# A change to a kernel

A Trainium2 kernel in raw Bass for eight cores. Each change is traced through the code before it is run; then its result is given, and at the end why.

## The inputs

From the reference program:

~~~python
kernel_name = 'mk_macaron_d1_jaxref_1024_e9ab5f'
~~~

The reference program's inputs, by name, type and shape, before any split over the cores:

~~~text
L0_attn_x: float32 [4, 4096, 1024]
L0_attn_A_log: float32 [128]
L0_attn_B_w: float32 [128, 1024]
L0_attn_B_b: float32 [128]
L0_attn_C_w: float32 [1024, 128]
L0_attn_C_b: float32 [1024]
L0_attn_norm_g: float32 [1024]
L0_attn_norm_b: float32 [1024]
L0_attn_ff1_w: float32 [512, 1536]
L0_attn_ff1_b: float32 [512]
L0_attn_ff2_w: float32 [512, 1536]
L0_attn_ff2_b: float32 [512]
L0_attn_ta_w: float32 [512, 1536]
L0_attn_ta_b: float32 [512]
L0_attn_tb_w: float32 [512, 1536]
L0_attn_tb_b: float32 [512]
L0_attn_out_w: float32 [1024, 512]
L0_attn_out_b: float32 [1024]
L0_ffn_w1: float32 [4096, 1024]
L0_ffn_conv_w: float32 [4096, 1, 3]
L0_ffn_conv_b: float32 [4096]
L0_ffn_w2: float32 [1024, 4096]
~~~

## The kernel

This version passes the check below. Parts that the changes do not touch are left out, as marked.

~~~python
import numpy as np
import concourse.bass as bass
import concourse.mybir as mybir
from concourse.bass_utils import run_bass_kernel_spmd
F32 = mybir.dt.float32
BF16 = mybir.dt.bfloat16
FP16 = mybir.dt.float16
FP8 = mybir.dt.float8e4
I32 = mybir.dt.int32
U8 = mybir.dt.uint8
AF = mybir.ActivationFunctionType
ALU = mybir.AluOpType
AX = mybir.AxisListType
ds = bass.ds
P = 128
S = 4096
D = 1024
DC = 8
HD = 4096
HC = 32
NS = 128
H = 512
KC = 4
LN_EPS = 1e-05
MAGIC = 1.5 * 2.0 ** 23
QOFF = 1536.0
LN1E8 = 18.420680743952367
XROWS = 2304
WLEN = 2176
YR = 48
T = 256
NG1, NG2 = 18, 17
NT1, NT2 = 9, 8
CN = 228
CL = 9
CW = 17
SJC = 230
ROUND_SLOT = {16: 0, 18: 1, 23: 2, 24: 3, 27: 4, 28: 5, 30: 6, 31: 7}
class Rows:
    def __init__(self, sp, i):
        self.group = sp.alloc_register()
        self.res = sp.alloc_register()
        sp.reg_mov(self.group, i * (4 * XROWS * D))
        sp.reg_mov(self.res, i * (4 * XROWS * D) + 4 * D)
        top = (2 * XROWS - P) * D * 4
        self.group_at = bass.RuntimeValue.of_register_unchecked(self.group, min_val=0, max_val=top)
        self.res_at = bass.RuntimeValue.of_register_unchecked(self.res, min_val=0, max_val=top)
def build_nc():
    nc = bass.Bass('TRN2', target_bir_lowering=False)
    dve, act, pe, pool, sp = nc.vector, nc.scalar, nc.tensor, nc.gpsimd, nc.sync
    def ext(name, shape, dt=F32):
        return nc.dram_tensor(name, shape, dt, kind='ExternalInput').ap()
    xall = ext('xall', [2 * XROWS * D])
    xbytes = xall.tensor.bitcast(U8)
# ... lines 55 to 69 left out
    obr = ext('obr', [1, D])
    ident = ext('ident', [P, P])
    pcore = ext('pcore', [P, 8])
    basebuf = nc.dram_tensor('basebuf', [XROWS, D], F32, kind='Internal').ap()
    x2buf = nc.dram_tensor('x2buf', [WLEN, D], F32, kind='Internal').ap()
    out = nc.dram_tensor('out', [2048, D], F32, kind='ExternalOutput').ap()
    size = {F32: 4, BF16: 2, FP16: 2, FP8: 1, I32: 4}
    top = [0]
    def at(name, offset, shape, dt=F32):
        n = size[dt]
        for k in shape[1:]:
            n *= k
        top[0] = max(top[0], offset + n)
        return nc.alloc_sbuf_tensor_at(name, shape, dt, offset=offset)
    O = 16512
# ... lines 85 to 88 left out
    RAW = O
    YB = O
    y = at('y', O, [P, YR, T])
    O += YR * T * 4
    QB = O
    q = at('q', O, [P, 3, HC, P], FP16)
    O += 3 * HC * P * 2
    XQT = O
# ... lines 97 to 100 left out
    xg = []
# ... lines 102 to 104 left out
    xqb = at('xqb', O, [P, D], BF16)
    O += D * 2
    x1t = []
# ... lines 108 to 110 left out
    MB = O
    M = at('M', O, [P, 4, T])
# ... lines 113 to 119 left out
    E = O
# ... lines 121 to 128 left out
    hC = at('hC', E, [P, KC, CN * CL], BF16)
    ow = at('ow', E + 16640, [P, KC, D], BF16)
    obhl = at('obhl', E + 24832, [P, D], BF16)
    Wp = at('Wp', E + 27200, [P, 1536], BF16)
    ab_ = {1: at('ab1', E + 23104, [P, 4, T]), 2: at('ab2', E + 26880, [P, 4, T])}
    O = E + 26880 + 4096
    raw = [at('raw0', W2Q + 16384, [P, HD])]
    for i in range(7):
        raw.append(at(f'raw{i + 1}', RAW + i * 16384, [P, HD]))
    Wh = at('Wh', YB, [P, KC, 1536], BF16)
    tbS1 = at('tbS1', YB + 12288, [P, 2, H])
    taS = at('taS', XQT, [P, KC, H])
    tbS0 = at('tbS0', XQT + 8192, [P, 2, H])
    wt = at('wt', YB + 16384, [P, WLEN])
    st_ = at('states', YB + 16384 + 8704, [P, WLEN + 4])
    sJ = at('sJ', YB + 16384 + 8704 + 8736, [P, CL, SJC], BF16)
    GB = YB + 16384 + 8704 + 8736 + 4160
    gate = [[at(f'gate{i}{j}', GB + (3 * j + i) * 928, [P, CN]) for j in range(2)] for i in range(3)]
    mixd = [at(f'mixd{j}', GB + 5568 + j * 928, [P, CN]) for j in range(2)]
    mixu = [at(f'mixu{j}', GB + 5568 + 1856 + j * 928, [P, CN]) for j in range(2)]
    assert GB + 5568 + 3712 <= YB + YR * T * 4
    hcur = [at(f'hcur{j}', MB + j * 1824, [P, KC, CN], BF16) for j in range(2)]
    def small(name, cols, dt=F32):
        nonlocal O
        t = at(name, O, [P, cols], dt)
        O += (cols * size[dt] + 31) // 32 * 32
        return t
    negc = small('negc', P, FP16)
    sel = small('sel', P, BF16)
# ... lines 158 to 176 left out
    cmag = small('cmag', 1)
    qoff = small('qoff', 1)
    chalf = small('chalf', 2)
# ... lines 180 to 183 left out
    m2h = small('m2h', 1)
    amx = small('amx', 2)
    ysc = small('ysc', 2)
    yrr = small('yrr', 2)
    scol = small('scol', 6)
    pbn = small('pbn', 12)
    pmv = small('pmv', 4)
    pco = small('pco', 4)
    ptm = small('ptm', 2)
    pam = small('pam', 1)
    psc = small('psc', 4)
    mbn = small('mbn', 12)
    mmv = small('mmv', 4)
    mve = small('mve', 2)
    mtm = small('mtm', 2)
    mrk = small('mrk', 4)
    mnm = small('mnm', 4)
# ... lines 201 to 205 left out
    bank = [nc.alloc_psum_tensor(f'bank{i}', [P, 512], F32) for i in range(8)]
    pA = bank[0:4]
    pB = bank[4:6]
    pT = bank[6]
    pM = bank[7]
    pTb = pT[:].bitcast(BF16)
    sem = nc.alloc_semaphore
# ... lines 213 to 233 left out
    pstat_part = sem('pstat_part')
    pstat_done = sem('pstat_done')
    pcoef_part = sem('pcoef_part')
    pcoef_done = sem('pcoef_done')
    xc_done = sem('xc_done')
    pamax_done = sem('pamax_done')
    pax = sem('pax')
    rnd_done = sem('rnd_done')
    xq_done = sem('xq_done')
    pT_done = sem('pT_done')
# ... lines 244 to 255 left out
    wp_done = sem('wp_done')
    op_done = sem('op_done')
    opadd_done = sem('opadd_done')
    xg_in = [sem('xg_in0'), sem('xg_in1')]
    xr_in = [sem('xr_in0'), sem('xr_in1')]
    st_out = [sem('st_out0'), sem('st_out1')]
    x2_out = [sem('x2_out0'), sem('x2_out1')]
    wx_in = sem('wx_in')
    whx_in = sem('whx_in')
    whta_in = sem('whta_in')
    whtb_in = [sem('whtb_in0'), sem('whtb_in1')]
    iota_done = sem('iota_done')
    exp_done = sem('exp_done')
    ssm = sem('ssm')
# ... lines 270 to 294 left out
    ob_in = sem('ob_in')
    ob_split = sem('ob_split')
    SMALL = 7
    SHIFT = -MAGIC
# ... lines 299 to 316 left out
    def weights_pool():
        pool.dma_start(CwT[:], Cwi.rearrange('(c p) n -> p c n', p=P)).then_inc(cw_in, 16)
    def weights_pe():
        pe.wait_ge(setup, 1)
        pe.transpose(pM[:, 0:P], lnb[:], idf[:]).then_inc(setup_pe, 1)
        pe.wait_ge(wmean, 1)
        pe.matmul(pM[:, 0:1], ones[:], tot[:], start=True, stop=True).then_inc(wmean_mm, 1)
        pe.wait_ge(bw_in, 16)
        pe.wait_ge(small_in, 16 * SMALL)
# ... lines 326 to 330 left out
        pe.wait_ge(setup, 3)
        pe.matmul(pM[:, 0:1], ones[:], tot[:], start=True, stop=True).then_inc(wmean_mm, 1)
    def weights_act():
        act.wait_ge(early_in, 48)
        act.activation(acol[:], lna[:], AF.Sigmoid).then_inc(setup_act, 1)
        act.wait_ge(setup_act, 1)
        act.activation(lna[:], acol[:], AF.Ln).then_inc(setup_act, 1)
        for c in range(16):
            act.wait_ge(wmean, 4 if c < 8 else 8)
            act.activation(raw[c % 8][:], raw[c % 8][:], AF.Identity, bias=cmag[:], scale=rw[:, c // 8:c // 8 + 1]).then_inc(wscaled, 1)
    def weights_dve():
        dve.memset(negc[:], -QOFF)
# ... lines 343 to 355 left out
        dve.wait_ge(setup_pe, 1)
        dve.tensor_reduce(lnmx[:], pM[:, 0:P], AX.X, ALU.max).then_inc(need_part, 1)
        dve.wait_ge(need_part, 1)
        dve.tensor_scalar(need[:], lnmx[:], 1921.0, -104.0, ALU.mult, ALU.is_gt).then_inc(need_part, 1)
# ... lines 360 to 364 left out
        for w in range(2):
            for c in range(8):
                dve.wait_ge(w_in[c], 16 * (w + 1))
                dve.tensor_reduce(asum[:, c:c + 1], raw[c][:], AX.X, ALU.add, apply_absolute_value=True).then_inc(absum, 1)
            dve.wait_ge(absum, 8 * (w + 1))
            dve.tensor_reduce(tot[:], asum[:], AX.X, ALU.add).then_inc(wmean, 1)
            dve.wait_ge(wmean_mm, w + 1)
            dve.tensor_scalar(mw[:, w:w + 1], pM[:, 0:1], 1.0 / (HD * D), 1e-05, ALU.mult, ALU.max).then_inc(wmean, 1)
            dve.wait_ge(wmean, 4 * w + 2)
            dve.reciprocal(rw[:, w:w + 1], mw[:, w:w + 1]).then_inc(wmean, 1)
            if w == 0:
                dve.wait_ge(small_in, 16 * SMALL)
                dve.tensor_scalar(convws[:], convws[:], mw[:, 0:1], None, ALU.mult).then_inc(wmean, 1)
                dve.tensor_copy(cbb[:], cbs[:])
                dve.wait_ge(bw_in, 16)
                for c in range(DC):
                    dve.tensor_scalar(Bwp[:, c, :], bwt32[:, c, :], gcol[:, c:c + 1], None, ALU.mult)
                dve.wait_ge(setup_pe, 2)
                dve.tensor_tensor(bbc[:], pM[:, 0:1], bbs[:], ALU.add).then_inc(setup, 1)
            else:
                dve.tensor_scalar(m2h[:], mw[:, 1:2], 0.5, None, ALU.mult).then_inc(wmean, 1)
            for c in range(8):
                n = 8 * w + c + 1
                dve.wait_ge(wscaled, n)
                dve.tensor_scalar(raw[c][:], raw[c][:], MAGIC + 1.0, MAGIC - 1.0, ALU.min, ALU.max).then_inc(wclip, 1)
                dve.wait_ge(wclip, n)
                if w == 0:
                    dve.tensor_scalar(w1q[:, c, :], raw[c][:], SHIFT, None, ALU.add, saturate=False).then_inc(wq_done, 1)
                else:
                    dve.tensor_scalar(w2q[:, 4 * c:4 * c + 4, :], raw[c][:].rearrange('p (k d) -> p k d', k=4), SHIFT, None,
                                      ALU.add, saturate=False).then_inc(wq_done, 1)
    NT = {1: NT1, 2: NT2}
    NG = {1: NG1, 2: NG2}
    def width(ph, j):
        return 128 if ph == 1 and j == 8 else T
    def halves(ph, t):
        return width(ph, t) // P
    def rows(ph, g):
        return 2 if ph == 2 and g == 16 else P
    def yslots(n, w):
        s0 = n % YR
        return y[:, s0:s0 + 4, 0:w]
    def x_load(ph, xw, g):
        if not 0 <= g < NG[ph]:
            return
        if g >= 2:
            sp.wait_ge(xq_done, g - 1)
        if ph == 1:
            sp.dma_start(xg[g % 2][:].bitcast(U8), bass.AP(xbytes, xw.group_at, [[4 * D, P], [1, 4 * D]])).then_inc(xg_in[g % 2], 16)
            sp.reg_add(xw.group, xw.group, 4 * P * D)
        else:
            n = rows(2, g)
            sp.dma_start(xg[g % 2][0:n, :], basebuf[126 + P * g:126 + P * g + n, :]).then_inc(xg_in[g % 2], 16)
    def x2_store(g):
        n = rows(2, g)
        sp.wait_ge(opadd_done, 2 * g + 2)
        sp.dma_start(x2buf[P * g:P * g + n, :], xg[g % 2][0:n, :]).then_inc(x2_out[g % 2], 16)
    def res_load(ph, xw, m):
        if m >= 2:
            sp.wait_ge(st_out[m % 2], 16 * (m // 2))
        if ph == 1:
            sp.dma_start(x1t[m % 2][:].bitcast(U8), bass.AP(xbytes, xw.res_at, [[4 * D, P], [1, 4 * D]])).then_inc(xr_in[m % 2], 16)
            sp.reg_add(xw.res, xw.res, 4 * P * D)
        else:
            sp.wait_ge(x2_out[m % 2], 16 * (m // 2 + 1))
            sp.wait_ge(x2_out[(m + 1) % 2], 16 * ((m + 1) // 2 + 1))
            sp.dma_start(x1t[m % 2][:], x2buf[P * m + 1:P * m + 1 + P, :]).then_inc(xr_in[m % 2], 16)
    def row_store(ph, m):
        if ph == 1:
            sp.wait_ge(base_done, m + 1)
            sp.dma_start(basebuf[P * m:P * m + P, :], x1t[m % 2][:]).then_inc(st_out[m % 2], 16)
        else:
            sp.wait_ge(evac_done, 2 * m + 2)
            sp.dma_start(out[P * m:P * m + P, :], x1t[m % 2][:]).then_inc(st_out[m % 2], 16)
    def ffn_sp(ph, xw):
        nt, ng = NT[ph], NG[ph]
        nm = 17 if ph == 1 else 16
        for gg in (0, 2):
            x_load(ph, xw, gg)
            x_load(ph, xw, gg + 1)
            if ph == 2:
                x2_store(gg)
                x2_store(gg + 1)
        x_load(ph, xw, 4)
        for j in range(nt + 3):
            if 0 <= 2 * (j - 3) + 1 < nm and j >= 3:
                row_store(ph, 2 * (j - 3) + 1)
            if 0 <= 2 * (j - 2) + 1 < nm and j >= 2:
                res_load(ph, xw, 2 * (j - 2) + 1)
            x_load(ph, xw, 2 * j + 5)
            if ph == 2 and 2 * j + 4 < ng:
                x2_store(2 * j + 4)
            if j >= 2 and 2 * (j - 2) < nm:
                row_store(ph, 2 * (j - 2))
            x_load(ph, xw, 2 * j + 6)
            if ph == 2 and 2 * j + 5 < ng:
                x2_store(2 * j + 5)
            if j >= 1 and 2 * (j - 1) < nm:
                res_load(ph, xw, 2 * (j - 1))
        sp.wait_ge(st_out[0], 16 * ((nm + 1) // 2))
        sp.wait_ge(st_out[1], 16 * (nm // 2))
    def ffn_pe(ph):
        nt, ng = NT[ph], NG[ph]
        n_p = n_m = 0
        pm_sem, pm_val = None, 0
        def turn_x(g):
            nonlocal n_p
            n = rows(ph, g)
            pe.wait_ge(xq_done, g + 1)
            if n_p:
                pe.wait_ge(xqT_done, n_p)
            if n_m:
                pe.wait_ge(xnT_done, n_m)
            for c in range(DC):
                tr = pe.transpose(pTb[:, c * P:c * P + n], xqb[0:n, c * P:(c + 1) * P], idb[0:n, 0:n])
            tr.then_inc(pT_done, 1)
            n_p += 1
        def turn_xn(m):
            nonlocal n_m
            pe.wait_ge(xn_done, m + 1)
            if n_p:
                pe.wait_ge(xqT_done, n_p)
            if n_m:
                pe.wait_ge(xnT_done, n_m)
            for c in range(DC):
                tr = pe.transpose(pTb[:, c * P:(c + 1) * P], xn[:, c * P:(c + 1) * P], idb[:])
            tr.then_inc(mT_done, 1)
            n_m += 1
        def project_b(m):
            nonlocal pm_sem, pm_val
            pe.wait_ge(xnT_done, m + 1)
            if pm_val:
                pe.wait_ge(pm_sem, pm_val)
            for c in range(DC):
                mm = pe.matmul(pM[:, 0:P], Bwp[:, c, :], xnT[:, c, :], start=c == 0, stop=c == DC - 1)
            mm.then_inc(bproj_done, 1)
            pm_sem, pm_val = bsb_done, m + 1
        def project_out(g, h):
            nonlocal pm_sem, pm_val
            n = rows(2, g)
            if g == 0 and h == 0:
                pe.wait_ge(hc_done, CL)
                pe.wait_ge(ow_in, 16)
                pe.wait_ge(ob_split, 4)
            if pm_val:
                pe.wait_ge(pm_sem, pm_val)
            for b in range(KC):
                pe.matmul(pM[0:n, :], hC[:, b, P * g:P * g + n], ow[:, b, 512 * h:512 * h + 512], start=b == 0, stop=False)
            pe.matmul(pM[0:n, :], sel[:, 0:n], obhl[:, 512 * h:512 * h + 512], start=False, stop=True).then_inc(op_done, 1)
            pm_sem, pm_val = opadd_done, 2 * g + h + 1
        for gg in (0, 2):
            if ph == 2:
                project_out(gg, 0)
                project_out(gg, 1)
                project_out(gg + 1, 0)
                project_out(gg + 1, 1)
            turn_x(gg)
            turn_x(gg + 1)
        for j in range(nt + 2):
            tw = width(ph, j)
            t = j - 2
            for k in range(HC):
                if j < nt:
                    n = HC * j + k
# ... lines 529 to 542 left out
                if 0 <= t and i < 2 * halves(ph, t):
# ... lines 544 to 555 left out
                    if k % 8 == 7:
                        pe.matmul(pB[e % 2][:], negc[:], S2[:, 512 * h:512 * h + 512], start=False, stop=True).then_inc(b_done, 1)
                if ph == 2 and k == 1 and 2 * j + 4 < ng:
                    project_out(2 * j + 4, 0)
# ... lines 560 to 563 left out
                if k == 8 and 1 <= j <= nt:
                    pe.wait_ge(fold_done, j)
                    if pm_val:
                        pe.wait_ge(pm_sem, pm_val)
                    for g in range(halves(ph, j - 1)):
                        tr = pe.transpose(pM[:, g * P:(g + 1) * P], rep[:, g, :], idf[:])
# ... lines 570 to 586 left out
                if k == 23 and ph == 1 and 1 <= j <= 8:
# ... lines 588 to 590 left out
                    if pm_val:
                        pe.wait_ge(pm_sem, pm_val)
                    for c in range(DC):
                        pe.matmul(pM[:, 0:256], CwT[:, c, :], wtmp[:, c, :], start=c == 0, stop=c == DC - 1)
# ... lines 595 to 603 left out
                    project_b(2 * (j - 2))
    def ffn_act(ph):
        nt, ng = NT[ph], NG[ph]
        def round_x(g):
            act.wait_ge(pamax_done, g + 1)
            n = rows(ph, g)
            act.activation(xg[g % 2][0:n, :], xg[g % 2][0:n, :], AF.Identity, bias=cmag[0:n, :],
                           scale=psc[0:n, 2 * (g % 2) + 1:2 * (g % 2) + 2]).then_inc(rnd_done, 1)
        def place_x(g):
            act.wait_ge(pT_done, g + 1)
            n = rows(ph, g)
            src = pTb.rearrange('p (c t) -> p c t', t=P)
            t, c0 = g // 2, P * (g % 2)
            if g % 2 == 1:
                act.activation(xqT[t % 3][:, :, c0:c0 + n], src[:, :, 0:n], AF.Identity).then_inc(xqT_done, 1)
            else:
                if t < nt:
                    act.activation(xqT[t % 3][:, :, c0:c0 + n], src[:, :, 0:n], AF.Identity)
                if t >= 1:
                    w = width(ph, t - 1)
                    ev = act.activation(xqT[(t - 1) % 3][:, :, w:w + 2], src[:, :, 0:2], AF.Identity)
                    ev.then_inc(xqT_done, 1)
                else:
                    act.activation(xqT[2][:, 0:1, 0:2], src[:, 0:1, 0:2], AF.Identity).then_inc(xqT_done, 1)
        def silu(t, b):
            act.wait_ge(conv_done, HC * t + 4 * b + 4)
            v = yslots(HC * t + 4 * b, width(ph, t))
            act.activation(v, v, AF.Silu).then_inc(silu_done, 1)
        def absolute(t, b):
            act.wait_ge(silu_done, 8 * t + b + 1)
            if b == 0:
                if t:
                    act.wait_ge(fold_done, t)
            else:
                if 7 * t + b - 1:
                    act.wait_ge(max_done, 7 * t + b - 1)
            w = width(ph, t)
            dst = ab_[ph] if b else M
            act.activation(dst[:, :, 0:w], yslots(HC * t + 4 * b, w), AF.Abs).then_inc(abs_done, 1)
        def round_y(t, b):
            act.wait_ge(scaled_done, 8 * t + b + 1)
            if t >= 1:
                act.wait_ge(b_done, 4 * (t - 1) + 2)
            w = width(ph, t)
            src = yslots(HC * t + 4 * b, w).rearrange('p k (g t) -> p k g t', t=P)
            step = 1 + t % 2
            dst = q[:, 0:(w // P - 1) * step + 1:step, 4 * b:4 * b + 4, :].rearrange('p g k t -> p k g t')
            act.activation(dst, src, AF.Identity, bias=qoff[:]).then_inc(round_done, 1)
        def place_xn(m):
            act.wait_ge(mT_done, m + 1)
            if m >= 1:
                act.wait_ge(bproj_done, m)
            act.activation(xnT[:].rearrange('p c t -> p (c t)'), pTb, AF.Identity).then_inc(xnT_done, 1)
        def keep_b(m):
            act.wait_ge(bproj_done, m + 1)
            act.activation(Bsb[:, P * m:P * m + P], pM[:, 0:P], AF.Identity, bias=bbc[:]).then_inc(bsb_done, 1)
        for gg in (0, 2):
            round_x(gg)
            round_x(gg + 1)
            place_x(gg)
            place_x(gg + 1)
        for j in range(nt + 3):
            tw = width(ph, j)
            for k in range(HC):
                if k in ROUND_SLOT and 1 <= j <= nt:
                    round_y(j - 1, ROUND_SLOT[k])
                if j < nt:
# ... lines 671 to 674 left out
                    act.activation(y[:, n % YR, 0:tw], pA[n % 4][:, 1:tw + 1], AF.Identity, bias=convbs[:, k:k + 1],
                                   scale=convws[:, 3 * k + 1:3 * k + 2]).then_inc(tap_done, 1)
                if k == 1 and ph == 1 and j == 1:
                    for h in range(2):
                        act.wait_ge(s2_mm, 1)
                        act.activation(S2[:, 512 * h:512 * h + 512], pB[h][:], AF.Identity).then_inc(s2_done, 1)
                if k == 1 and ph == 1 and j >= 3 and 2 * (j - 3) < 17:
                    keep_b(2 * (j - 3))
# ... lines 683 to 694 left out
                if k == 13 and 1 <= j <= nt:
# ... lines 696 to 698 left out
                    w = width(ph, j - 1)
                    act.activation(Rb[:, 0:w], pM[:, 0:w], AF.Identity).then_inc(rb_done, 1)
                if k == 15 and 2 * j + 4 < ng:
                    round_x(2 * j + 4)
# ... lines 703 to 710 left out
    def ffn_dve(ph):
        nt, ng = NT[ph], NG[ph]
        n_st = n_pa = n_ms = n_yc = 0
        def add_out(g, h):
            n = rows(2, g)
            dve.wait_ge(op_done, 2 * g + h + 1)
            if h == 0:
                dve.wait_ge(xg_in[g % 2], 16 * (g // 2 + 1))
            v = xg[g % 2][0:n, 512 * h:512 * h + 512]
            dve.tensor_tensor(v, pM[0:n, :], v, ALU.add).then_inc(opadd_done, 1)
        def stat_x(g):
            nonlocal n_st
            n = rows(ph, g)
            if ph == 1:
                dve.wait_ge(xg_in[g % 2], 16 * (g // 2 + 1))
            else:
                dve.wait_ge(opadd_done, 2 * g + 2)
            if g >= 2:
                dve.wait_ge(pcoef_done, g - 1)
            if g:
                dve.wait_ge(pstat_done, g)
            dve.bn_stats(pbn[0:n, 0:6], xg[g % 2][0:n, 0:512])
            dve.bn_stats(pbn[0:n, 6:12], xg[g % 2][0:n, 512:1024]).then_inc(pstat_part, 1)
            n_st += 1
            dve.wait_ge(pstat_part, n_st)
            dve.bn_aggr(pmv[0:n, 2 * (g % 2):2 * (g % 2) + 2], pbn[0:n, :]).then_inc(pstat_done, 1)
        def amax_x(g):
            nonlocal n_pa
            n = rows(ph, g)
            a = 2 * (g % 2)
            dve.wait_ge(xc_done, g + 1)
            if g >= 2:
                dve.wait_ge(xq_done, g - 1)
            dve.tensor_reduce(pam[0:n, :], xg[g % 2][0:n, :], AX.X, ALU.max, apply_absolute_value=True).then_inc(pax, 1)
            n_pa += 1
            dve.wait_ge(pax, n_pa)
            dve.tensor_scalar(psc[0:n, a:a + 1], pam[0:n, :], 1e-05, 1.0 / 127.0, ALU.max, ALU.mult).then_inc(pax, 1)
            n_pa += 1
            dve.wait_ge(pax, n_pa)
            if ph == 2 and g in (0, 16):
                dve.reciprocal(psc[0:n, a + 1:a + 2], psc[0:n, a:a + 1]).then_inc(pax, 1)
                n_pa += 1
                dve.wait_ge(pax, n_pa)
                col = 2 if g == 0 else 3
                dve.tensor_tensor(psc[0:n, a:a + 1], psc[0:n, a:a + 1], pcs[0:n, col:col + 1], ALU.mult).then_inc(pamax_done, 1)
            else:
                dve.reciprocal(psc[0:n, a + 1:a + 2], psc[0:n, a:a + 1]).then_inc(pamax_done, 1)
        def take_max(t, b):
            dve.wait_ge(abs_done, 8 * t + b + 1)
            if b >= 2:
                dve.wait_ge(max_done, 7 * t + b - 1)
            w = width(ph, t)
            dve.tensor_tensor(M[:, :, 0:w], M[:, :, 0:w], ab_[ph][:, :, 0:w], ALU.max).then_inc(max_done, 1)
        def fold(t):
            w = width(ph, t)
            dve.wait_ge(max_done, 7 * t + 7)
            dve.tensor_tensor(M[:, 0:2, 0:w], M[:, 0:2, 0:w], M[:, 2:4, 0:w], ALU.max).then_inc(fold_half, 1)
            dve.wait_ge(fold_half, t + 1)
            if t:
                dve.wait_ge(repT_done, t)
            dve.tensor_tensor(rep[:].rearrange('p g t -> p (g t)')[:, 0:w], M[:, 0, 0:w], M[:, 1, 0:w], ALU.max).then_inc(fold_done, 1)
        def y_scale(t):
            nonlocal n_yc
# ... lines 774 to 776 left out
            if t:
                dve.wait_ge(rep_done, t)
            dve.tensor_reduce(amx[:, 0:ng_], pM[:, 0:ng_ * P].rearrange('p (g t) -> p g t', t=P), AX.X, ALU.max).then_inc(ychain, 1)
            n_yc += 1
            dve.wait_ge(ychain, n_yc)
            dve.tensor_scalar(ysc[:, 0:ng_], amx[:, 0:ng_], 1e-05, 1.0 / 127.0, ALU.max, ALU.mult).then_inc(ychain, 1)
            n_yc += 1
            dve.wait_ge(ychain, n_yc)
# ... lines 785 to 789 left out
        def evacuate(t, i):
            e = 4 * t + i
            g, h = i // 2, i % 2
            m = 2 * t + g
            dve.wait_ge(b_done, e + 1)
            dve.wait_ge(rep_done, t + 1)
            if h == 0:
                dve.wait_ge(xr_in[m % 2], 16 * (m // 2 + 1))
            v = x1t[m % 2][:, 512 * h:512 * h + 512]
            dve.scalar_tensor_tensor(v, pB[e % 2][:], scol[:, 2 * (t % 3) + g:2 * (t % 3) + g + 1], v, ALU.mult, ALU.add).then_inc(evac_done, 1)
        def stat_out(m, h):
            nonlocal n_ms
            dve.wait_ge(evac_done, 2 * m + h + 1)
            if m:
                dve.wait_ge(mstat_done, m)
            dve.bn_stats(mbn[:, 6 * h:6 * h + 6], x1t[m % 2][:, 512 * h:512 * h + 512]).then_inc(mstat_part, 1)
            n_ms += 1
            if h == 1:
                dve.wait_ge(mstat_part, n_ms)
                if m >= 2:
                    dve.wait_ge(mcoef_done, m - 1)
                dve.bn_aggr(mmv[:, 2 * (m % 2):2 * (m % 2) + 2], mbn[:]).then_inc(mstat_done, 1)
        def tap2(j, k):
            n = HC * j + k
            w = width(ph, j)
            v = y[:, n % YR, 0:w]
            dve.wait_ge(conv1_done, n + 1)
            dve.scalar_tensor_tensor(v, pA[n % 4][:, 2:w + 2], convws[:, 3 * k + 2:3 * k + 3], v, ALU.mult, ALU.add).then_inc(conv_done, 1)
        def fold_weights(p):
            dve.wait_ge(wfold_done, p + 1)
            dve.tensor_tensor(bcr[:, 2 * p:2 * p + 2], pM[:, 256:258], gbs[:, 2 * p:2 * p + 2], ALU.add)
            if p < 4:
                dve.tensor_copy(Wp[:, 256 * p:256 * p + 256], pM[:, 0:256]).then_inc(wp_done, 1)
            elif p < 6:
                dve.tensor_scalar(wta[:, 256 * (p - 4):256 * (p - 3)], pM[:, 0:256], 0.1, None, ALU.mult).then_inc(wp_done, 1)
            else:
                dve.wait_ge(wp_done, p - 1)
                dve.tensor_tensor(Wp[:, 1024 + 256 * (p - 6):1024 + 256 * (p - 5)], pM[:, 0:256], wta[:, 256 * (p - 6):256 * (p - 5)],
                                  ALU.add).then_inc(wp_done, 1)
        for gg in (0, 2):
            for g in (gg, gg + 1):
                if ph == 2:
                    add_out(g, 0)
                    add_out(g, 1)
                stat_x(g)
            amax_x(gg)
            amax_x(gg + 1)
        for j in range(nt + 3):
            tw = width(ph, j)
            t = j - 2
            for k in range(HC):
                if j < nt:
                    n = HC * j + k
                    v = y[:, n % YR, 0:tw]
                    dve.wait_ge(tap_done, n + 1)
                    dve.scalar_tensor_tensor(v, pA[n % 4][:, 0:tw], convws[:, 3 * k:3 * k + 1], v, ALU.mult, ALU.add).then_inc(conv1_done, 1)
                    if k:
                        tap2(j, k - 1)
# ... lines 848 to 887 left out
                    stat_out(2 * t + 1, 0)
                if k == 27 and 2 * j + 5 < ng:
                    amax_x(2 * j + 5)
    def ffn_pool(ph):
        nt, ng = NT[ph], NG[ph]
        n_pc = n_mc = 0
        def coef_x(g):
            nonlocal n_pc
            n = rows(ph, g)
            a = 2 * (g % 2)
            ve, tm, rs = ptm[0:n, 0:1], ptm[0:n, 1:2], pco[0:n, a:a + 1]
            pool.wait_ge(pstat_done, g + 1)
            if g >= 2:
                pool.wait_ge(xc_done, g - 1)
            pool.tensor_scalar(ve, pmv[0:n, a + 1:a + 2], LN_EPS, None, ALU.add).then_inc(pcoef_part, 1)
            pool.wait_ge(pcoef_part, n_pc + 1)
            pool.tensor_tensor(rs, ve, chalf[0:n, 0:1], ALU.pow).then_inc(pcoef_part, 1)
            pool.wait_ge(pcoef_part, n_pc + 2)
            pool.tensor_tensor(tm, rs, rs, ALU.mult).then_inc(pcoef_part, 1)
            pool.wait_ge(pcoef_part, n_pc + 3)
            pool.tensor_tensor(tm, tm, ve, ALU.mult).then_inc(pcoef_part, 1)
            pool.wait_ge(pcoef_part, n_pc + 4)
            pool.tensor_scalar(tm, tm, -0.5, 1.5, ALU.mult, ALU.add).then_inc(pcoef_part, 1)
            pool.wait_ge(pcoef_part, n_pc + 5)
            pool.tensor_tensor(rs, rs, tm, ALU.mult).then_inc(pcoef_part, 1)
            pool.wait_ge(pcoef_part, n_pc + 6)
            pool.tensor_scalar(pco[0:n, a + 1:a + 2], pmv[0:n, a:a + 1], rs, -1.0, ALU.mult, ALU.mult).then_inc(pcoef_done, 1)
            n_pc += 6
        def center(g):
            n = rows(ph, g)
            a = 2 * (g % 2)
            pool.wait_ge(pcoef_done, g + 1)
            if ph == 2:
                pool.wait_ge(x2_out[g % 2], 16 * (g // 2 + 1))
            pool.tensor_scalar(xg[g % 2][0:n, :], xg[g % 2][0:n, :], pco[0:n, a:a + 1], pco[0:n, a + 1:a + 2],
                               ALU.mult, ALU.add).then_inc(xc_done, 1)
        def norm_out(m):
            a = 2 * (m % 2)
            pool.wait_ge(mcoef_done, m + 1)
            if m >= 1:
                pool.wait_ge(mT_done, m)
            pool.tensor_scalar(xn[:], x1t[m % 2][:], mrk[:, a + 1:a + 2], mnm[:, a + 1:a + 2], ALU.mult, ALU.add).then_inc(xn_done, 1)
        def base_out(m):
            a = 2 * (m % 2)
            pool.wait_ge(xn_done, m + 1)
            pool.tensor_scalar(x1t[m % 2][:], x1t[m % 2][:], mop[:, m % 2:m % 2 + 1], mnm[:, a:a + 1], ALU.mult, ALU.add).then_inc(base_done, 1)
        def quant_x(g):
            n = rows(ph, g)
            a = 2 * (g % 2)
            pool.wait_ge(rnd_done, g + 1)
            if g >= 1:
                pool.wait_ge(pT_done, g)
            pool.tensor_scalar(xqb[0:n, :], xg[g % 2][0:n, :], SHIFT, psc[0:n, a:a + 1], ALU.add, ALU.mult).then_inc(xq_done, 1)
        def coef_out(m):
            nonlocal n_mc
            a = 2 * (m % 2)
            mean, var = mmv[:, a:a + 1], mmv[:, a + 1:a + 2]
            rk = mrk[:, a:a + 2]
            pool.wait_ge(mstat_done, m + 1)
            if m >= 2:
                pool.wait_ge(base_done, m - 1)
            pool.tensor_scalar(mve[:, 0:1], var, LN_EPS, None, ALU.add)
            pool.tensor_scalar(mve[:, 1:2], var, 1.0 + LN_EPS, LN_EPS * LN_EPS, ALU.mult, ALU.add).then_inc(mcoef_part, 1)
            pool.wait_ge(mcoef_part, n_mc + 1)
            pool.tensor_tensor(rk, mve[:], chalf[:], ALU.pow).then_inc(mcoef_part, 1)
            pool.wait_ge(mcoef_part, n_mc + 2)
            pool.tensor_tensor(mtm[:], rk, rk, ALU.mult).then_inc(mcoef_part, 1)
            pool.wait_ge(mcoef_part, n_mc + 3)
            pool.tensor_tensor(mtm[:], mtm[:], mve[:], ALU.mult).then_inc(mcoef_part, 1)
            pool.wait_ge(mcoef_part, n_mc + 4)
            pool.tensor_scalar(mtm[:], mtm[:], -0.5, 1.5, ALU.mult, ALU.add).then_inc(mcoef_part, 1)
            pool.wait_ge(mcoef_part, n_mc + 5)
            pool.tensor_tensor(rk, rk, mtm[:], ALU.mult).then_inc(mcoef_part, 1)
            pool.wait_ge(mcoef_part, n_mc + 6)
            pool.tensor_scalar(mop[:, m % 2:m % 2 + 1], mrk[:, a:a + 1], 1.0, None, ALU.add)
            pool.tensor_scalar(mnm[:, a:a + 2], rk, mean, -1.0, ALU.mult, ALU.mult).then_inc(mcoef_done, 1)
            n_mc += 6
        def scale_y(t, b):
            w = width(ph, t)
            if b == 0:
                pool.wait_ge(rb_done, t + 1)
            v = yslots(HC * t + 4 * b, w)
            pool.tensor_tensor(v, v, Rb[:, 0:w].unsqueeze(1).to_broadcast([P, 4, w]), ALU.mult).then_inc(scaled_done, 1)
        if ph == 1:
            pool.wait_ge(setup, 3)
            pool.dma_start(wtmp[:], Wx4[:, 0:256].rearrange('(c p) m -> p c m', p=P)).then_inc(wx_in, 16)
        for gg in (0, 2):
            coef_x(gg)
            center(gg)
            coef_x(gg + 1)
            center(gg + 1)
            quant_x(gg)
            quant_x(gg + 1)
        for j in range(nt + 2):
            t = j - 1
            if ph == 1 and 2 <= j <= 8:
                pool.wait_ge(wfold_done, j - 1)
                pool.dma_start(wtmp[:], Wx4[:, 256 * (j - 1):256 * j].rearrange('(c p) m -> p c m', p=P)).then_inc(wx_in, 16)
            if ph == 1 and j == nt:
# ... lines 987 to 1019 left out
    def ssm_pool():
        pool.wait_ge(round_done, 8 * NT1)
        pool.iota(wt[:], [[1, WLEN]], channel_multiplier=0, allow_small_or_imprecise_dtypes=True).then_inc(iota_done, 1)
        pool.wait_ge(cw_in, 16)
        pool.wait_ge(wx_in, 128)
        pool.wait_ge(whx_in, 16)
        pool.wait_ge(whta_in, 16)
        pool.wait_ge(whtb_in[0], 16)
        pool.wait_ge(whtb_in[1], 16)
        pool.dma_reset(range(wx_in.num, whtb_in[1].num + 1))
    def ssm_act():
        act.wait_ge(ssm, 3)
        act.activation(wt[:], wt[:], AF.Exp).then_inc(exp_done, 1)
# ... lines 1033 to 1056 left out
        dve.tensor_scalar(tofs[:], tofs[:], 2048.0, None, ALU.add)
        dve.tensor_copy(sJ[:], st_[:, 108:108 + CL * SJC].rearrange('p (c k) -> p k c', k=CL))
        dve.wait_ge(whx_in, 16)
    NSTEP = CW + CL
    def cfc_pool():
        pool.dma_start(ow[:], owT.rearrange('(k p) d -> p k d', p=P)).then_inc(ow_in, 16)
        pool.dma_start(x1t[0][0:1, :], obr).then_inc(ob_in, 16)
        pool.dma_start(x1t[0][32:33, :], obr).then_inc(ob_in, 16)
        hv = hC[:].rearrange('p b (c k) -> p b c k', k=CL)
        for s in range(CW, NSTEP):
            pool.wait_ge(h_done, 4 * s + 4)
            pool.tensor_copy(hv[:, :, :, s - CW], hcur[s % 2][:]).then_inc(hc_done, 1)
    def cfc_pe():
        for s in range(NSTEP):
# ... lines 1071 to 1073 left out
            def cols(i):
                c0 = 512 * (i % 3) + P * (i // 3)
                return slice(c0, c0 + P)
# ... lines 1077 to 1100 left out
    def cfc_act():
        for s in range(NSTEP):
            for i in range(12):
                n = 12 * s + i
                b, f = i // 3, i % 3
                act.wait_ge(gate_mm, n + 1)
                if n >= 6:
                    act.wait_ge(h_done, (n - 6) // 3 + 1)
                act.activation(gate[f][b % 2][:], bank[n % 8][:, 0:CN], AF.Tanh, bias=bcr[:, 4 * f + b:4 * f + b + 1],
                               scale=0.5 if f == 2 else 1.0).then_inc(gate_done, 1)
    def cfc_dve():
        for s in range(NSTEP):
            for b in range(4):
# ... lines 1114 to 1116 left out
                dve.wait_ge(gate_done, 3 * n + 2)
                dve.tensor_tensor(mixd[b % 2][:], f2[:], f1[:], ALU.subtract).then_inc(mix_d, 1)
                dve.wait_ge(gate_done, 3 * n + 3)
                dve.wait_ge(mix_d, n + 1)
# ... lines 1121 to 1124 left out
                if s in (CW - CL, CW):
                    c = 1 if s == CW - CL else 0
                    dve.scalar_tensor_tensor(hh, mixu[b % 2][:], 0.5, f1[:], ALU.mult, ALU.add).then_inc(mix_h, 1)
                    dve.wait_ge(mix_h, b + 1 + (4 if s == CW else 0))
                    dve.tensor_tensor(hh[:, c:c + 1], hh[:, c:c + 1], pcs[:, 4:5], ALU.mult).then_inc(h_done, 1)
                else:
                    dve.scalar_tensor_tensor(hh, mixu[b % 2][:], 0.5, f1[:], ALU.mult, ALU.add).then_inc(h_done, 1)
    def bias_dve():
        ob32 = x1t[0]
        dve.memset(obhl[:], 0.0).then_inc(ob_split, 1)
        dve.wait_ge(ob_split, 1)
        dve.wait_ge(ob_in, 32)
        dve.tensor_copy(obhl[0:1, :], ob32[0:1, :])
        dve.tensor_copy(obhl[32:33, :], ob32[32:33, :]).then_inc(ob_split, 1)
        dve.wait_ge(ob_split, 2)
        dve.tensor_tensor(ob32[32:33, :], ob32[32:33, :], obhl[32:33, :], ALU.subtract).then_inc(ob_split, 1)
        dve.wait_ge(ob_split, 3)
        dve.tensor_copy(obhl[32:33, :], ob32[32:33, :]).then_inc(ob_split, 1)
    weights_sp()
    weights_pool()
# ... lines 1145 to 1173 left out
    def arr(name):
        return np.asarray(inputs[name], f32)
# ... lines 1176 to 1179 left out
    def cols(v, n):
        return np.ascontiguousarray(v.reshape(n, P).T)
# ... lines 1182 to 1219 left out
def kernel(**inputs):
    in_maps = _prep_inputs(inputs)
    nc = build_nc()
    res = run_bass_kernel_spmd(nc, in_maps, core_ids=list(range(8)))
    full = np.empty((4, S, D), np.float32)
    for c in range(8):
        b, hf = c // 2, c % 2
        full[b, 2048 * hf:2048 * (hf + 1), :] = np.asarray(res.results[c]['out'])
    return full
~~~

## The check

Each version is built for the chip and then run in the instruction-level simulator with its race detector on. The run must end, and the outputs must be finite and agree with the reference within bounds. A version can fail by a data race, a semaphore race, a deadlock, NaN or inf, wrong values, a read of memory that it has not written, or a refusal by the build. The simulator fills memory that was never written with NaN and refuses most reads of bytes that still belong to an earlier tile.

## Change 1, to the kernel above

~~~diff
--- before.py
+++ after.py
@@ -139,6 +139,7 @@
     tbS1 = at('tbS1', YB + 12288, [P, 2, H])
     taS = at('taS', XQT, [P, KC, H])
     tbS0 = at('tbS0', XQT + 8192, [P, 2, H])
+    ob32 = at('ob32', XQT, [P, D])
     wt = at('wt', YB + 16384, [P, WLEN])
     st_ = at('states', YB + 16384 + 8704, [P, WLEN + 4])
     sJ = at('sJ', YB + 16384 + 8704 + 8736, [P, CL, SJC], BF16)
@@ -187,11 +188,11 @@
     yrr = small('yrr', 2)
     scol = small('scol', 6)
     pbn = small('pbn', 12)
-    pmv = small('pmv', 4)
-    pco = small('pco', 4)
-    ptm = small('ptm', 2)
+    pmv = small('pmv', 8)
+    pco = small('pco', 8)
+    ptm = small('ptm', 4)
     pam = small('pam', 1)
-    psc = small('psc', 4)
+    psc = small('psc', 8)
     mbn = small('mbn', 12)
     mmv = small('mmv', 4)
     mve = small('mve', 2)
@@ -260,6 +261,8 @@
     xr_in = [sem('xr_in0'), sem('xr_in1')]
     st_out = [sem('st_out0'), sem('st_out1')]
     x2_out = [sem('x2_out0'), sem('x2_out1')]
+    xh_in = [sem('xh_in0'), sem('xh_in1')]
+    xh_out = [sem('xh_out0'), sem('xh_out1')]
     wx_in = sem('wx_in')
     whx_in = sem('whx_in')
     whta_in = sem('whta_in')
@@ -401,33 +404,45 @@
         return width(ph, t) // P
     def rows(ph, g):
         return 2 if ph == 2 and g == 16 else P
+    def xbuf(g):
+        return x1t[g - 2] if g in (2, 3) else xg[g % 2]
+    def x_in(g):
+        return xh_in[g - 2] if g in (2, 3) else xg_in[g % 2]
+    def x2_stored(g):
+        return xh_out[g - 2] if g in (2, 3) else x2_out[g % 2]
+    def x_turn(g):
+        return 1 if g < 4 else g // 2
     def yslots(n, w):
         s0 = n % YR
         return y[:, s0:s0 + 4, 0:w]
+    def out_bank(g, h):
+        return (pA + pB + [pM, pT])[2 * g + h] if g < 4 else pM
     def x_load(ph, xw, g):
         if not 0 <= g < NG[ph]:
             return
-        if g >= 2:
-            sp.wait_ge(xq_done, g - 1)
+        if g >= 4:
+            sp.wait_ge(xq_done, g - 3 if g < 6 else g - 1)
         if ph == 1:
-            sp.dma_start(xg[g % 2][:].bitcast(U8), bass.AP(xbytes, xw.group_at, [[4 * D, P], [1, 4 * D]])).then_inc(xg_in[g % 2], 16)
+            sp.dma_start(xbuf(g)[:].bitcast(U8), bass.AP(xbytes, xw.group_at, [[4 * D, P], [1, 4 * D]])).then_inc(x_in(g), 16)
             sp.reg_add(xw.group, xw.group, 4 * P * D)
         else:
             n = rows(2, g)
-            sp.dma_start(xg[g % 2][0:n, :], basebuf[126 + P * g:126 + P * g + n, :]).then_inc(xg_in[g % 2], 16)
+            sp.dma_start(xbuf(g)[0:n, :], basebuf[126 + P * g:126 + P * g + n, :]).then_inc(x_in(g), 16)
     def x2_store(g):
         n = rows(2, g)
         sp.wait_ge(opadd_done, 2 * g + 2)
-        sp.dma_start(x2buf[P * g:P * g + n, :], xg[g % 2][0:n, :]).then_inc(x2_out[g % 2], 16)
+        sp.dma_start(x2buf[P * g:P * g + n, :], xbuf(g)[0:n, :]).then_inc(x2_stored(g), 16)
     def res_load(ph, xw, m):
         if m >= 2:
             sp.wait_ge(st_out[m % 2], 16 * (m // 2))
+        else:
+            sp.wait_ge(xq_done, m + 3)
         if ph == 1:
             sp.dma_start(x1t[m % 2][:].bitcast(U8), bass.AP(xbytes, xw.res_at, [[4 * D, P], [1, 4 * D]])).then_inc(xr_in[m % 2], 16)
             sp.reg_add(xw.res, xw.res, 4 * P * D)
         else:
-            sp.wait_ge(x2_out[m % 2], 16 * (m // 2 + 1))
-            sp.wait_ge(x2_out[(m + 1) % 2], 16 * ((m + 1) // 2 + 1))
+            sp.wait_ge(x2_stored(m), 16 * x_turn(m))
+            sp.wait_ge(x2_stored(m + 1), 16 * x_turn(m + 1))
             sp.dma_start(x1t[m % 2][:], x2buf[P * m + 1:P * m + 1 + P, :]).then_inc(xr_in[m % 2], 16)
     def row_store(ph, m):
         if ph == 1:
@@ -439,12 +454,11 @@
     def ffn_sp(ph, xw):
         nt, ng = NT[ph], NG[ph]
         nm = 17 if ph == 1 else 16
-        for gg in (0, 2):
-            x_load(ph, xw, gg)
-            x_load(ph, xw, gg + 1)
-            if ph == 2:
-                x2_store(gg)
-                x2_store(gg + 1)
+        for g in range(4):
+            x_load(ph, xw, g)
+        if ph == 2:
+            for g in range(4):
+                x2_store(g)
         x_load(ph, xw, 4)
         for j in range(nt + 3):
             if 0 <= 2 * (j - 3) + 1 < nm and j >= 3:
@@ -506,20 +520,21 @@
                 pe.wait_ge(hc_done, CL)
                 pe.wait_ge(ow_in, 16)
                 pe.wait_ge(ob_split, 4)
-            if pm_val:
+            if g >= 4 and pm_val:
                 pe.wait_ge(pm_sem, pm_val)
+            dst = out_bank(g, h)
             for b in range(KC):
-                pe.matmul(pM[0:n, :], hC[:, b, P * g:P * g + n], ow[:, b, 512 * h:512 * h + 512], start=b == 0, stop=False)
-            pe.matmul(pM[0:n, :], sel[:, 0:n], obhl[:, 512 * h:512 * h + 512], start=False, stop=True).then_inc(op_done, 1)
-            pm_sem, pm_val = opadd_done, 2 * g + h + 1
-        for gg in (0, 2):
-            if ph == 2:
-                project_out(gg, 0)
-                project_out(gg, 1)
-                project_out(gg + 1, 0)
-                project_out(gg + 1, 1)
-            turn_x(gg)
-            turn_x(gg + 1)
+                pe.matmul(dst[0:n, :], hC[:, b, P * g:P * g + n], ow[:, b, 512 * h:512 * h + 512], start=b == 0, stop=False)
+            pe.matmul(dst[0:n, :], sel[:, 0:n], obhl[:, 512 * h:512 * h + 512], start=False, stop=True).then_inc(op_done, 1)
+            if dst is pM:
+                pm_sem, pm_val = opadd_done, 2 * g + h + 1
+        if ph == 2:
+            for g in range(4):
+                project_out(g, 0)
+                project_out(g, 1)
+            pe.wait_ge(opadd_done, 8)
+        for g in range(4):
+            turn_x(g)
         for j in range(nt + 2):
             tw = width(ph, j)
             t = j - 2
@@ -607,8 +622,8 @@
         def round_x(g):
             act.wait_ge(pamax_done, g + 1)
             n = rows(ph, g)
-            act.activation(xg[g % 2][0:n, :], xg[g % 2][0:n, :], AF.Identity, bias=cmag[0:n, :],
-                           scale=psc[0:n, 2 * (g % 2) + 1:2 * (g % 2) + 2]).then_inc(rnd_done, 1)
+            a = 2 * (g % 4)
+            act.activation(xbuf(g)[0:n, :], xbuf(g)[0:n, :], AF.Identity, bias=cmag[0:n, :], scale=psc[0:n, a + 1:a + 2]).then_inc(rnd_done, 1)
         def place_x(g):
             act.wait_ge(pT_done, g + 1)
             n = rows(ph, g)
@@ -657,11 +672,14 @@
         def keep_b(m):
             act.wait_ge(bproj_done, m + 1)
             act.activation(Bsb[:, P * m:P * m + P], pM[:, 0:P], AF.Identity, bias=bbc[:]).then_inc(bsb_done, 1)
-        for gg in (0, 2):
-            round_x(gg)
-            round_x(gg + 1)
-            place_x(gg)
-            place_x(gg + 1)
+        round_x(0)
+        round_x(1)
+        place_x(0)
+        place_x(1)
+        round_x(2)
+        place_x(2)
+        round_x(3)
+        place_x(3)
         for j in range(nt + 3):
             tw = width(ph, j)
             for k in range(HC):
@@ -715,33 +733,33 @@
             n = rows(2, g)
             dve.wait_ge(op_done, 2 * g + h + 1)
             if h == 0:
-                dve.wait_ge(xg_in[g % 2], 16 * (g // 2 + 1))
-            v = xg[g % 2][0:n, 512 * h:512 * h + 512]
-            dve.tensor_tensor(v, pM[0:n, :], v, ALU.add).then_inc(opadd_done, 1)
+                dve.wait_ge(x_in(g), 16 * x_turn(g))
+            v = xbuf(g)[0:n, 512 * h:512 * h + 512]
+            dve.tensor_tensor(v, out_bank(g, h)[0:n, :], v, ALU.add).then_inc(opadd_done, 1)
         def stat_x(g):
             nonlocal n_st
             n = rows(ph, g)
             if ph == 1:
-                dve.wait_ge(xg_in[g % 2], 16 * (g // 2 + 1))
+                dve.wait_ge(x_in(g), 16 * x_turn(g))
             else:
                 dve.wait_ge(opadd_done, 2 * g + 2)
-            if g >= 2:
-                dve.wait_ge(pcoef_done, g - 1)
+            if g >= 4:
+                dve.wait_ge(xc_done, g - 3)
             if g:
                 dve.wait_ge(pstat_done, g)
-            dve.bn_stats(pbn[0:n, 0:6], xg[g % 2][0:n, 0:512])
-            dve.bn_stats(pbn[0:n, 6:12], xg[g % 2][0:n, 512:1024]).then_inc(pstat_part, 1)
+            dve.bn_stats(pbn[0:n, 0:6], xbuf(g)[0:n, 0:512])
+            dve.bn_stats(pbn[0:n, 6:12], xbuf(g)[0:n, 512:1024]).then_inc(pstat_part, 1)
             n_st += 1
             dve.wait_ge(pstat_part, n_st)
-            dve.bn_aggr(pmv[0:n, 2 * (g % 2):2 * (g % 2) + 2], pbn[0:n, :]).then_inc(pstat_done, 1)
+            dve.bn_aggr(pmv[0:n, 2 * (g % 4):2 * (g % 4) + 2], pbn[0:n, :]).then_inc(pstat_done, 1)
         def amax_x(g):
             nonlocal n_pa
             n = rows(ph, g)
-            a = 2 * (g % 2)
+            a = 2 * (g % 4)
             dve.wait_ge(xc_done, g + 1)
-            if g >= 2:
-                dve.wait_ge(xq_done, g - 1)
-            dve.tensor_reduce(pam[0:n, :], xg[g % 2][0:n, :], AX.X, ALU.max, apply_absolute_value=True).then_inc(pax, 1)
+            if g >= 4:
+                dve.wait_ge(xq_done, g - 3)
+            dve.tensor_reduce(pam[0:n, :], xbuf(g)[0:n, :], AX.X, ALU.max, apply_absolute_value=True).then_inc(pax, 1)
             n_pa += 1
             dve.wait_ge(pax, n_pa)
             dve.tensor_scalar(psc[0:n, a:a + 1], pam[0:n, :], 1e-05, 1.0 / 127.0, ALU.max, ALU.mult).then_inc(pax, 1)
@@ -826,14 +844,24 @@
                 dve.wait_ge(wp_done, p - 1)
                 dve.tensor_tensor(Wp[:, 1024 + 256 * (p - 6):1024 + 256 * (p - 5)], pM[:, 0:256], wta[:, 256 * (p - 6):256 * (p - 5)],
                                   ALU.add).then_inc(wp_done, 1)
-        for gg in (0, 2):
-            for g in (gg, gg + 1):
-                if ph == 2:
-                    add_out(g, 0)
-                    add_out(g, 1)
-                stat_x(g)
-            amax_x(gg)
-            amax_x(gg + 1)
+        def quant_head(g):
+            dve.wait_ge(rnd_done, g + 1)
+            if g:
+                dve.wait_ge(pT_done, g)
+            dve.tensor_scalar(xqb[:], xbuf(g)[:], SHIFT, psc[:, 2 * g:2 * g + 1], ALU.add, ALU.mult).then_inc(xq_done, 1)
+        for g in range(4):
+            if ph == 2:
+                add_out(g, 0)
+                add_out(g, 1)
+            stat_x(g)
+        amax_x(0)
+        amax_x(1)
+        quant_head(0)
+        quant_head(1)
+        amax_x(2)
+        quant_head(2)
+        amax_x(3)
+        quant_head(3)
         for j in range(nt + 3):
             tw = width(ph, j)
             t = j - 2
@@ -891,17 +919,18 @@
     def ffn_pool(ph):
         nt, ng = NT[ph], NG[ph]
         n_pc = n_mc = 0
-        def coef_x(g):
+        def coef_x(g, c=1):
             nonlocal n_pc
             n = rows(ph, g)
-            a = 2 * (g % 2)
-            ve, tm, rs = ptm[0:n, 0:1], ptm[0:n, 1:2], pco[0:n, a:a + 1]
-            pool.wait_ge(pstat_done, g + 1)
-            if g >= 2:
-                pool.wait_ge(xc_done, g - 1)
-            pool.tensor_scalar(ve, pmv[0:n, a + 1:a + 2], LN_EPS, None, ALU.add).then_inc(pcoef_part, 1)
+            a = 2 * (g % 4)
+            z = a + 2 * c
+            ve, tm, rs = ptm[0:n, 0:c], ptm[0:n, 2:2 + c], pco[0:n, a:z:2]
+            pool.wait_ge(pstat_done, g + c)
+            if g >= 4:
+                pool.wait_ge(xc_done, g - 3)
+            pool.tensor_scalar(ve, pmv[0:n, a + 1:z:2], LN_EPS, None, ALU.add).then_inc(pcoef_part, 1)
             pool.wait_ge(pcoef_part, n_pc + 1)
-            pool.tensor_tensor(rs, ve, chalf[0:n, 0:1], ALU.pow).then_inc(pcoef_part, 1)
+            pool.tensor_tensor(rs, ve, chalf[0:n, 0:c], ALU.pow).then_inc(pcoef_part, 1)
             pool.wait_ge(pcoef_part, n_pc + 2)
             pool.tensor_tensor(tm, rs, rs, ALU.mult).then_inc(pcoef_part, 1)
             pool.wait_ge(pcoef_part, n_pc + 3)
@@ -909,18 +938,16 @@
             pool.wait_ge(pcoef_part, n_pc + 4)
             pool.tensor_scalar(tm, tm, -0.5, 1.5, ALU.mult, ALU.add).then_inc(pcoef_part, 1)
             pool.wait_ge(pcoef_part, n_pc + 5)
-            pool.tensor_tensor(rs, rs, tm, ALU.mult).then_inc(pcoef_part, 1)
-            pool.wait_ge(pcoef_part, n_pc + 6)
-            pool.tensor_scalar(pco[0:n, a + 1:a + 2], pmv[0:n, a:a + 1], rs, -1.0, ALU.mult, ALU.mult).then_inc(pcoef_done, 1)
-            n_pc += 6
+            pool.tensor_tensor(rs, rs, tm, ALU.mult).then_inc(pcoef_done, c)
+            n_pc += 5
         def center(g):
             n = rows(ph, g)
-            a = 2 * (g % 2)
+            a = 2 * (g % 4)
             pool.wait_ge(pcoef_done, g + 1)
             if ph == 2:
-                pool.wait_ge(x2_out[g % 2], 16 * (g // 2 + 1))
-            pool.tensor_scalar(xg[g % 2][0:n, :], xg[g % 2][0:n, :], pco[0:n, a:a + 1], pco[0:n, a + 1:a + 2],
-                               ALU.mult, ALU.add).then_inc(xc_done, 1)
+                pool.wait_ge(x2_stored(g), 16 * x_turn(g))
+            pool.tensor_scalar(xbuf(g)[0:n, :], xbuf(g)[0:n, :], pmv[0:n, a:a + 1], pco[0:n, a:a + 1],
+                               ALU.subtract, ALU.mult).then_inc(xc_done, 1)
         def norm_out(m):
             a = 2 * (m % 2)
             pool.wait_ge(mcoef_done, m + 1)
@@ -933,11 +960,11 @@
             pool.tensor_scalar(x1t[m % 2][:], x1t[m % 2][:], mop[:, m % 2:m % 2 + 1], mnm[:, a:a + 1], ALU.mult, ALU.add).then_inc(base_done, 1)
         def quant_x(g):
             n = rows(ph, g)
-            a = 2 * (g % 2)
+            a = 2 * (g % 4)
             pool.wait_ge(rnd_done, g + 1)
             if g >= 1:
                 pool.wait_ge(pT_done, g)
-            pool.tensor_scalar(xqb[0:n, :], xg[g % 2][0:n, :], SHIFT, psc[0:n, a:a + 1], ALU.add, ALU.mult).then_inc(xq_done, 1)
+            pool.tensor_scalar(xqb[0:n, :], xbuf(g)[0:n, :], SHIFT, psc[0:n, a:a + 1], ALU.add, ALU.mult).then_inc(xq_done, 1)
         def coef_out(m):
             nonlocal n_mc
             a = 2 * (m % 2)
@@ -971,13 +998,10 @@
         if ph == 1:
             pool.wait_ge(setup, 3)
             pool.dma_start(wtmp[:], Wx4[:, 0:256].rearrange('(c p) m -> p c m', p=P)).then_inc(wx_in, 16)
-        for gg in (0, 2):
-            coef_x(gg)
-            center(gg)
-            coef_x(gg + 1)
-            center(gg + 1)
-            quant_x(gg)
-            quant_x(gg + 1)
+        for g in (0, 2):
+            coef_x(g, 2)
+            center(g)
+            center(g + 1)
         for j in range(nt + 2):
             t = j - 1
             if ph == 1 and 2 <= j <= 8:
@@ -1060,8 +1084,8 @@
     NSTEP = CW + CL
     def cfc_pool():
         pool.dma_start(ow[:], owT.rearrange('(k p) d -> p k d', p=P)).then_inc(ow_in, 16)
-        pool.dma_start(x1t[0][0:1, :], obr).then_inc(ob_in, 16)
-        pool.dma_start(x1t[0][32:33, :], obr).then_inc(ob_in, 16)
+        pool.dma_start(ob32[0:1, :], obr).then_inc(ob_in, 16)
+        pool.dma_start(ob32[32:33, :], obr).then_inc(ob_in, 16)
         hv = hC[:].rearrange('p b (c k) -> p b c k', k=CL)
         for s in range(CW, NSTEP):
             pool.wait_ge(h_done, 4 * s + 4)
@@ -1130,7 +1154,6 @@
                 else:
                     dve.scalar_tensor_tensor(hh, mixu[b % 2][:], 0.5, f1[:], ALU.mult, ALU.add).then_inc(h_done, 1)
     def bias_dve():
-        ob32 = x1t[0]
         dve.memset(obhl[:], 0.0).then_inc(ob_split, 1)
         dve.wait_ge(ob_split, 1)
         dve.wait_ge(ob_in, 32)
~~~

### Trace

1. Hunks in order.
- `ob32 = at('ob32', XQT, [P, D])`: 4096 B at XQT, over `taS` and `xqT`.
- `pmv`, `pco`, `psc` go from 4 to 8 columns and `ptm` from 2 to 4.
- New semaphores `xh_in` and `xh_out`, between `x2_out` and `wx_in`.
- Helpers `xbuf`, `x_in`, `x2_stored`, `x_turn`, `out_bank`. Groups 2 and 3 live in `x1t[0]` and `x1t[1]`, and projections of groups 0 to 3 use eight banks.
- `x_load`, `x2_store`, `res_load`: new buffers and waits. The `ffn_sp`, `ffn_pe` and `ffn_act` heads are reordered.
- `ffn_dve`: parameter slots g%4, and `quant_head` on DVE for g<4.
- `ffn_pool`: paired `coef_x`, `center` as (x-mean)*rs, no head `quant_x`.
- `cfc_pool` and `bias_dve` use the new `ob32`.

2. Space. `small` rounds to 32 B. Eight fp32 columns are 32 B, and 4 columns already took 32 B. `ptm` goes from 8 to 16 B, still 32. `ob32` ends at XQT+4096, inside the range that `taS` and `tbS0` already cover. There is no growth.

3. Does any load reach a buffer in use? `x_load(4)` into `xg[0]` waits `xq_done` >= 1, the quantisation of group 0. `x_load(5)` waits 2. `x_load(6)` waits 5, which is group 4, the previous occupant. `x_load(16)` waits 15, group 14. In phase 2 the x2 store also reads the buffer, but `center(g)` waits `x2_stored(g)` first, so `xq_done` covers that read.

4. Counts. `xg_in[0]` rises for g = 0, 4, 6, ..., and `x_turn` gives 1, 2, 3: 16, 32, 48. `xh_in[0]` gets 16 once per phase. `x2_stored(4)` waits 32 on `x2_out[0]`, its second store. `res_load(1)` needs groups 1 and 2: `x2_out[1]` >= 16 and `xh_out[0]` >= 16. `res_load(15)` needs `x2_out[1]` at 112 (g=1,5,...,15 is seven stores) and `x2_out[0]` at 128 (g=0,4,...,16 is eight). Both totals match.

5. `x1t` reuse. `res_load(0)` waits `xq_done` >= 3 and `res_load(1)` waits 4, so groups 2 and 3 have been quantised. Loads of `m` use `xr_in`, which the head does not touch, so `evacuate` still sees 16*(m//2+1).

6. Phase-2 banks. The list index 2g+h runs 0 to 7: pA0..3, pB0, pB1, pM, pT. Earlier readers are the `cfc_act` tanh reads. `hc_done` >= CL follows `h_done` 104, which follows every gate read, so all banks are idle. DVE reads each bank after its own `op_done`, and PE by then writes a different one. `pe.wait_ge(opadd_done, 8)` precedes `turn_x(0)` on pT and the conv matmuls on pA. For (3,0), `pm_val` becomes 7; (3,1) uses pT and leaves it. Each group opens with `start=b == 0`.

7. Head deadlock? SP issues four loads, then stores on `opadd_done` 2, 4, 6, 8. DVE does `add_out` and `stat_x` for 0 to 3 with no wait on Pool, since `xc_done` applies only for g>=4. Pool's `coef_x(0, 2)` waits `pstat_done` 2 and `coef_x(2, 2)` waits 4. DVE then runs amax 0, 1, quant 0, 1, amax 2, quant 2, amax 3, quant 3. ACT runs round 0, 1, place 0, 1, round 2, place 2, round 3, place 3. `quant_head(1)` needs `pT_done` 1, from `turn_x(0)` after `xq_done` 1. `turn_x(1)` needs `xqT_done` 1 from `place_x(0)`. `round_x(2)` needs `pamax_done` 3, after `quant_head(1)`. `place_x(2)` needs `pT_done` 3, after `quant_head(2)`. The chain always advances.

8. `xq_done` has two incrementing engines. Pool's `quant_x(4)` waits `pT_done` >= 4, reached only after `turn_x(3)` saw `xq_done` 4. DVE's four increments are therefore before Pool's fifth. The same wait closes the write of `xqb`.

9. Pool coefficients. For g=0, c=2: a=0, z=4, `pmv[:,1:4:2]` is columns 1 and 3, `pco[:,0:4:2]` is 0 and 2. For g=2: columns 5, 7 and 4, 6. For g=5, c=1: `pmv[:,3:4:2]`, `pco[:,2:4:2]`, one column each. Five `pcoef_part` increments match `n_pc += 5`. `pcoef_done` gains 2, 2, then 1 each, and `center(4)` waits 5. `coef_out` already uses both columns of `chalf` as the exponent for the same Newton step, so they hold one value. `ptm` reuse is covered because `center` waits `pcoef_done`.

10. `then_inc(pcoef_done, c)` with c=2 on a compute instruction. The Trainium skill's key constraints say compute semaphores increment by 1. Every printed compute increment is 1. Whether an immediate of 2 is refused is not shown, so this stays a risk.

11. Arithmetic of `center`: (x - mean)*rs equals the old x*rs - mean*rs. Both pointer scalars are fp32. `pmv` slot g%4 is overwritten only after `xc_done` >= g-3, and `psc` after `xq_done` >= g-3. `quant_head` uses slot 2g for g<4, the same as 2*(g%4).

12. `ob32` against `taS`. The DMA is issued on Pool after `pool.wait_ge(whta_in, 16)`, which means the load of `taS` has landed. Is DVE's reading of `taS` finished? Its reader sits in the left-out part of `ssm_dve` or `cfc_dve`, and the lines that join the stages are left out. This is not guessed at. Later, `xqT` is written by ACT only after PE passed `ob_split` 4, which closes the other end. The move itself is needed: phase 2's `x_load(2)` into `x1t[0]` has no wait and would have met the old `ob32`.

13. Phase-1 loads of groups 2 and 3 land in `x1t` without an `xq_done` wait. The raw weight buffers cover this area. `xg` lies in it too and was already loaded first. The gate before `ffn_sp` is in left-out lines and cannot be compared with the last chunk.

14. Clearing between phases. Counts restart at 16 in phase 2, so DMA semaphores are reset somewhere unseen. `xh_in` and `xh_out` are allocated between `x2_out` and `wx_in`, likely inside the range that is reset. The printed `dma_reset` starts at `wx_in` and is unaffected.

15. Weighing. No printed line gives a certain failure. The open points are `ob32` over `taS`, early `x1t` loads, the reset range and the increment of 2. The riskiest new access with a printed closure is the DVE and Pool sharing of `xqb` and `xq_done`, closed by `pool.wait_ge(pT_done, g)`. The forecast is a pass, with a data race as the main alternative.

Verdict before the run: it passes the check (chance of passing: 66 in 100).

### Result

The version passed the check. It also gave the right result on a Trainium2 chip.

## Why change 1 passed

A near version failed with a data race:

~~~text
RaceCondition: Single-core race (core 0)
WRITE(x1t0_53) without proper synchronization with prior op WRITE(x1t0_53) that updates ob_in to 16, but this WRITE only waited on ob_in >= 0. Both are SDMA packets (numbered per (queue, engine) ring, over the whole run, in the order their producers registered them): prior is packets on SWDGE queue 0 (qPoolDynamic) engines 0,1,2,3,4,5,6,7,8,9,10,11,12,13,14,15 (#14 on engine 0); current is packets on HWDGE queue of SP (qSPDynamicHW) engines 0,1,2,3,4,5,6,7,8,9,10,11,12,13,14,15 (#81 on engine 0): different DMA queues, and nothing but a waited semaphore orders packets across queues. Remedy: wai [cut]
[cut]
~~~

From that version to this one:

~~~diff
--- before.py
+++ after.py
@@ -140,4 +140,5 @@
     taS = at('taS', XQT, [P, KC, H])
     tbS0 = at('tbS0', XQT + 8192, [P, 2, H])
+    ob32 = at('ob32', XQT, [P, D])
     wt = at('wt', YB + 16384, [P, WLEN])
     st_ = at('states', YB + 16384 + 8704, [P, WLEN + 4])
@@ -1084,6 +1085,6 @@
     def cfc_pool():
         pool.dma_start(ow[:], owT.rearrange('(k p) d -> p k d', p=P)).then_inc(ow_in, 16)
-        pool.dma_start(x1t[0][0:1, :], obr).then_inc(ob_in, 16)
-        pool.dma_start(x1t[0][32:33, :], obr).then_inc(ob_in, 16)
+        pool.dma_start(ob32[0:1, :], obr).then_inc(ob_in, 16)
+        pool.dma_start(ob32[32:33, :], obr).then_inc(ob_in, 16)
         hv = hC[:].rearrange('p b (c k) -> p b c k', k=CL)
         for s in range(CW, NSTEP):
@@ -1154,5 +1155,4 @@
                     dve.scalar_tensor_tensor(hh, mixu[b % 2][:], 0.5, f1[:], ALU.mult, ALU.add).then_inc(h_done, 1)
     def bias_dve():
-        ob32 = x1t[0]
         dve.memset(obhl[:], 0.0).then_inc(ob_split, 1)
         dve.wait_ge(ob_split, 1)
~~~

The easiest place to break was phase 2's head. `x_load` now waits only under `if g >= 4:`, so `x_load(2)` writes `xbuf(2)`, which is `x1t[0]`, as soon as SP reaches it. In the near version Pool's `pool.dma_start(x1t[0][0:1, :], obr)` wrote the same buffer, and nothing that SP had waited on covered it.

The message names that pair: the prior write on `qPoolDynamic` raises `ob_in` to 16, and the current write on `qSPDynamicHW` "only waited on ob_in >= 0". That the current write is `x_load(2)` is likely; the message prints no source line. The rule, that only a waited semaphore orders packets across queues, is in the message and in the Trainium skill's DMA page.

In the passing kernel before the change, `x1t[0]` was first loaded in phase 2 by `res_load(0)`. That load waited on `x2_out`, hence on `opadd_done`, `op_done` and PE's `pe.wait_ge(ob_split, 4)`.

Now `ob32 = at('ob32', XQT, [P, D])` takes the scratch out of SP's way. At the far end, phase 2's `xqT` writes in `place_x` wait on `pT_done`. PE transposes only after `project_out(0, 0)` has waited on `ob_split` 4, after DVE's last read of `ob32`. At the near end, the readers of `taS` are in left-out lines.

The trace in hindsight. The forecast was right. Step 12 decided it: it saw that `x_load(2)` "has no wait and would have met the old `ob32`", and closed the later end with `ob_split` 4. Step 15 listed `ob32` over `taS` among its open points, and named the sharing of `xqb` and `xq_done` as the riskiest new access with a printed closure.



The result settles, for this program, the open doubts of steps 10, 12, 13 and 14: the increment of 2 was accepted, and the checker reported no race over `taS` or the early `x1t` loads and no fault from the semaphore reset. The chip run gave the right result; a single right run does not prove those orders on the chip. Steps 12, 13 and 14 rested on left-out lines; the reset range in step 14 and the single value of `chalf` in step 9 were inferred.

To carry over. When a load is moved into another buffer and loses its wait, list every other user of that buffer, one-off scratch DMAs on another queue included, and find the waited semaphore between them. If the scratch is moved instead, check both ends of its new region.
